# A change to a kernel

A Trainium2 kernel in raw Bass. Each change is traced through the code before it is run; then its result is given, and at the end why.

## The kernel

This version passes the check below. Parts that the changes do not touch are left out, as marked.

~~~python
from contextlib import ExitStack
import concourse.bass as bass
from concourse import mybir
ALU = mybir.AluOpType
ACT = mybir.ActivationFunctionType
F32 = mybir.dt.float32
BF16 = mybir.dt.bfloat16
I16 = mybir.dt.int16
AX_X = mybir.AxisListType.X
P = 128
QMAX = 127.0
SMALLEST_SCALE = 1e-8
MAGIC = 12582912.0
LOW = 0x4200
PAD = 4
STEP = 8
FIRST = 2
SECOND = 5
def adaln_ffn(nc, x, x_first, x_slabs, cond_ctx_bias, taps, w_gate_up, w_down, out):
    N, C, L = x.shape
    CI = P // (2 * STEP)
    GROUPS = C // CI
    INTER = w_down.shape[1]
    assert N == P and CI == 8 and L == 512
    KT = L // P
    JT = -(-INTER // P)
    TAIL = INTER - (JT - 1) * P
    assert w_gate_up.shape == (JT * P, 2, L)
    SPAN = 512 // CI
    SPANS = L // SPAN
    SLOTS = GROUPS * SPANS
    PAIRS = SPANS // 2
    BLOCKS = (SPAN + 2 * PAD) // STEP
    REACH = STEP + 2 * PAD
    BAND = CI * REACH
    NEW = SPAN // STEP
    SLAB_BLOCKS = PAIRS * NEW + 1
    SLAB = SLAB_BLOCKS * N
    HALVES = (slice(0, P // 2), slice(P // 2, P))
# ... lines 40 to 42 left out
    TPG = CI * P
    TILES = C
    PIECES = ((0, 512), (512, 512), (1024, INTER - 1024))
    NP = len(PIECES)
    LAST_PARTS = ((0, 320), (320, L))
    H_BUFS, SG_BUFS, HQ_BUFS, HQT_BUFS, XO_BUFS, YQ_BUFS, WDQ_BUFS = 3, 2, 2, 6, 4, 4, 2
    LAG = 4
    LATE = 8
    W_SLOTS = 10
    LAST_BY_DVE = 864
    LAST = TILES - 1
    ENDING = TILES - 2
    assert ENDING == 30
    FRONT = 8
    with ExitStack() as ctx:
        def sb(name, shape, dt=F32):
            return ctx.enter_context(nc.sbuf_tensor(name, shape, dt))
        def sem(name):
            return ctx.enter_context(nc.semaphore(name))
        xq_mem = sb("xq_mem", [P, C * KT * N], BF16)
        wgu_t = sb("wgu_t", [P, 2, KT, INTER], BF16)
        wd_t = sb("wd_t", [P, JT, L], BF16)
        wd_scale_row = sb("wd_scale_row", [P, L])
        gu_scale_row = sb("gu_scale_row", [P, 2, INTER])
        sg_mem = sb("sg_mem", [P, SG_BUFS * INTER])
        slab0_taps0 = sb("slab0_taps0", [P, BAND + SLAB])
        slab1 = sb("slab1", [P, SLAB])
        y_mem = sb("y_mem", [P, CI * L])
        h_mem = sb("h_mem", [P, H_BUFS * INTER])
        hq_mem = sb("hq_mem", [P, (HQ_BUFS + HQT_BUFS) * (JT * P // 2) + 2 * L])
        yq_mem = sb("yq_mem", [P, YQ_BUFS * L], BF16)
        xo_mem = sb("xo_mem", [P, XO_BUFS * L])
        band_rest = sb("band_rest", [P, (GROUPS - 1) * BAND])
        ident = sb("ident", [P, P])
        ident_bf = sb("ident_bf", [P, P], BF16)
        small_sb = sb("small_sb", [P, N + 2 * C])
        silu_trial = sb("silu_trial", [P, 1])
        ones = nc.const_aps.tensor(1.0, [P, 512], BF16)
        shift = sb("shift", [P, C])
        gu_max = sb("gu_max", [P, JT, 9])
        gu_scale_mem = sb("gu_scale", [P, JT, 3, 4])
        gu_scale = gu_scale_mem[:, :, 0, 0:2]
        gu_inv = sb("gu_inv", [P, JT, 2])
        d_max = sb("d_max", [P, KT])
        d_scale = sb("d_scale", [P, KT])
        d_inv = sb("d_inv", [P, KT])
        y_part = sb("y_part", [P, 2, CI, SPANS // 2])
        y_max = sb("y_max", [P, 2, CI + 1])
        x_scale_mem = sb("x_scale", [P, GROUPS, 3, 4])
        x_inv = sb("x_inv", [P, GROUPS, CI + 1])
        h_max = sb("h_max", [P, C])
        last_tops = sb("last_tops", [P, 2])
        h_scale = sb("h_scale", [P, C])
        h_inv = sb("h_inv", [P, C])
        slab0 = slab0_taps0[:, BAND:]
        slab_words = [slab0, slab1[:, :]]
        slabs = [words.rearrange("p (b n) -> p b n", n=N) for words in slab_words]
        def pair_blocks(k):
            g, i = divmod(k, PAIRS)
            return slabs[g % 2][:, NEW * i:NEW * i + BLOCKS, :]
        def new_words(k):
            i = k % PAIRS
            return slice(N * (NEW * i + (1 if i else 0)), N * (NEW * i + BLOCKS))
        def x_scale_of(i):
            g, c = divmod(i, CI)
            return x_scale_mem[:, g, c // 3, c % 3:c % 3 + 1]
        def band(g):
            words = band_rest[:, BAND * (g - 1):BAND * g] if g else slab0_taps0[:, 0:BAND]
            return words.rearrange("p (c o) -> p c o", c=CI)
        xq_t = xq_mem[:, :].rearrange("p (g k t) -> p g k t", g=GROUPS, k=KT)
        y_early = xq_mem[:, 2 * CI * KT * N:].bitcast(F32)
        y = [(y_early if g == 1 else y_mem[:, :]).rearrange("p (c l) -> p c l", c=CI) for g in range(GROUPS)]
        yq = yq_mem[:, :].rearrange("p (c l) -> p c l", c=YQ_BUFS)
        W_WORDS = 2 * L
        W_LOW = 6
# ... lines 118 to 121 left out
        def low_half(words):
            return words.bitcast(BF16).rearrange("p (l h) -> p h l", h=2)[:, 0, :]
        W_LAST = hq_mem.shape[1] - INTER
        assert W_LAST >= W_WORDS * 5
        wd_in = [slab0[:, INTER * i:INTER * (i + 1)] for i in range(KT - 1)] + [hq_mem[:, W_LAST:]]
        HQ_WORDS = JT * P // 2
        assert 3 * INTER <= SLAB and WDQ_BUFS * HQ_WORDS <= XO_BUFS * L
# ... lines 129 to 132 left out
        hq_t = [hq_mem[:, b * HQ_WORDS:(b + 1) * HQ_WORDS].bitcast(BF16).rearrange("p (j n) -> p j n", n=P)
                for b in range(HQ_BUFS, HQ_BUFS + HQT_BUFS)]
        last_out = sg[(TILES - 2) % SG_BUFS][:, 0:L]
        down_out = hq_mem[:, (HQ_BUFS + HQT_BUFS) * HQ_WORDS:].rearrange("p (b l) -> p b l", b=2)
        xo = xo_mem[:, :].rearrange("p (c l) -> p c l", c=XO_BUFS)
        assert LATE * L <= SLAB and LATE % XO_BUFS == 0
        xo_late = slab0[:, 0:LATE * L].rearrange("p (c l) -> p c l", c=LATE)
        def xo_of(i):
            return xo[:, i % XO_BUFS, :] if i < TILES - LATE else xo_late[:, i - (TILES - LATE), :]
        banks = [ctx.enter_context(nc.psum_tensor(f"bank{i}", [P, 512], F32)) for i in range(8)]
        gate_bank, up_bank, down_bank = banks[0:2], banks[2:4], banks[4:6]
        xq_bank, w_bank = gate_bank, up_bank
        def conv_bank(q):
            return banks[(6, 7, 4, 5)[q % 4] if q < FRONT or q >= 3 * SPANS else (6, 7)[q % 2]]
        def conv_before(q):
            return q - 2 if FRONT + 2 <= q < 3 * SPANS + 2 else q - 4
        BY_ACT = [2, 4, 5] + list(range(8, 18)) + list(range(19, 32, 2))
        BY_DVE = [q for q in range(SLOTS) if q not in BY_ACT]
        def halves(bank):
            return bank[:, :].bitcast(BF16)
        small_in = sem("small_in")
        first_in = sem("first_in")
        second_in = sem("second_in")
        pair_in = [sem(f"pair_in{k}") for k in range(SLOTS // 2)]
        w_tile_in = [sem(f"w_tile_in{s}") for s in range(W_SLOTS)]
        wd_tile_in = [sem(f"wd_tile_in{o}") for o in range(KT)]
        ident_step = sem("ident_step")
        ctx_done = sem("ctx_done")
# ... lines 161 to 168 left out
        y_max_ready = sem("y_max_ready")
        x_scale_ready = sem("x_scale_ready")
        x_inv_ready = sem("x_inv_ready")
        y_rounded = sem("y_rounded")
        yq_ready = sem("yq_ready")
        yq_turned = [sem(f"yq_turned{b}") for b in range(YQ_BUFS)]
        xq_turned = sem("xq_turned")
        xq_copied = sem("xq_copied")
        gu_max_ready = sem("gu_max_ready")
        gu_scale_ready = sem("gu_scale_ready")
        gu_inv_ready = sem("gu_inv_ready")
        w_rounded = sem("w_rounded")
        w_turned = sem("w_turned")
        w_copied = sem("w_copied")
        d_max_ready = sem("d_max_ready")
        d_scale_ready = sem("d_scale_ready")
        d_inv_ready = sem("d_inv_ready")
        d_rounded = sem("d_rounded")
        wdq_ready = sem("wdq_ready")
        wd_turned = [sem(f"wd_turned{b}") for b in range(WDQ_BUFS)]
        wd_row_turned = sem("wd_row_turned")
        wd_row_copied = sem("wd_row_copied")
        pad_zero = sem("pad_zero")
        gate_done = sem("gate_done")
        up_done = sem("up_done")
        gate_scaled = sem("gate_scaled")
        silu_done = sem("silu_done")
        silu_scaled = sem("silu_scaled")
        h_ready = sem("h_ready")
        h_max_ready = sem("h_max_ready")
        h_scale_ready = sem("h_scale_ready")
        h_inv_ready = sem("h_inv_ready")
        last_h_rounded = sem("last_h_rounded")
        last_hq_ready = sem("last_hq_ready")
        last_tops_ready = sem("last_tops_ready")
        last_but_one_ready = sem("last_but_one_ready")
        last_ready = [sem(f"last_ready{part}") for part in range(2)]
        h_rounded = sem("h_rounded")
        hq_ready = sem("hq_ready")
        hq_turned = [sem(f"hq_turned{b}") for b in range(HQT_BUFS)]
        down_done = sem("down_done")
        down_scaled = sem("down_scaled")
        out_ready = sem("out_ready")
# ... lines 212 to 217 left out
        ROW_PARTS = ((0, 4), (4, 8), (8, JT))
        XQ_USES = [("scales", 0, 0), ("scales", 0, 1), ("tokens", 0, 0), ("scales", 1, 0), ("scales", 1, 1),
                   ("scales", 2, 0), ("scales", 2, 1)]
        XQ_BANKS = [gate_bank[0], gate_bank[1], gate_bank[0], gate_bank[1], up_bank[1], down_bank[1], down_bank[0]]
        W_LATE = 6
        BY_PE = 2
        def use(kind, part, m):
            return XQ_USES.index((kind, part, m))
        def xq_bank_of(n):
            return XQ_BANKS[n]
        def w_bank_of(j):
            return w_bank[j % 2] if j < W_LATE else down_bank[j % 2]
        LOOP = 7
        PAIRS_AT = {7: 9, 9: 10, 11: 11}
        FOURS_AT = {17: 3 * PAIRS, 19: 3 * PAIRS + 2}
        CHANNELS_AT = {7: [10, 11], 8: [12, 13], 9: [14, 15]}
        CHANNELS_AT.update({first + i: [c + 2 * i, c + 2 * i + 1]
                            for first, c in ((13, 2 * CI), (22, 3 * CI)) for i in range(CI // 2)})
        LOADS_AT = {7: 10, 9: 11, 11: 12, 13: 13, 15: 14, 17: 15}
        def spans_at(i, by):
            first = 2 * FOURS_AT.get(i, PAIRS_AT.get(i, 0))
            n = 4 if i in FOURS_AT else 2 if i in PAIRS_AT else 0
            return [q for q in range(first, first + n) if q in by]
        def down_bank_of(i):
            return banks[6 + i % 2] if TILES - 3 <= i < TILES - 1 else down_bank[i % 2]
        def conv_bank_free(engine, q):
            if q in BY_ACT:
                engine.wait_ge(conv_copied, BY_ACT.index(q) + 1)
            else:
                engine.wait_ge(y_ready, BY_DVE.index(q) + 1)
        def y_free(engine, g):
            engine.wait_ge(yq_ready, CI * (1 if g == 2 else 3) - BY_PE)
            engine.wait_ge(xq_turned, use("tokens", 0, 0) + 1)
        def rows(j):
            return P if j < JT - 1 else TAIL
        block = ctx.enter_context(nc.Block())
        @block.sync
        def _(sp):
            def load_first():
                sp.dma_start(slab0_taps0[:, 0:BAND + FIRST * N], x_first).then_inc(first_in, 16)
            def load_third():
                words = slice(SECOND * N, BLOCKS * N)
                sp.dma_start(slab0[:, words], x_slabs[0, :, words]).then_inc(pair_in[0], 16)
            def load_pair(k):
                g, i = divmod(k, PAIRS)
                if i == 0 and g == 2:
                    sp.wait_ge(wdq_ready, KT - 1)
                elif i == 0 and g == 3:
                    sp.wait_ge(conv_done, 2 * SPANS)
                words = new_words(k)
                sp.dma_start(slab_words[g % 2][:, words], x_slabs[g, :, words]).then_inc(pair_in[k], 16)
            def load_taps_of_group_1():
                sp.dma_start(band_rest[:, 0:BAND], taps[:, 0:BAND]).then_inc(taps_1_in, 16)
            def load_other_taps():
                sp.dma_start(band_rest[:, BAND:], taps[:, BAND:]).then_inc(taps_rest_in, 16)
            def load_w(j):
                if j >= W_SLOTS:
                    sp.wait_ge(w_turned, j - W_SLOTS + 1)
                sp.dma_start(w_in[j % W_SLOTS], w_gate_up[P * j:P * (j + 1), :, :])\
                    .then_inc(w_tile_in[j % W_SLOTS], 16)
            def load_w_down(o):
                if o == KT - 1:
                    sp.wait_ge(w_turned, 6)
                else:
                    sp.wait_ge(conv_done, SPANS)
                sp.dma_start(wd_in[o], w_down[P * o:P * (o + 1), :]).then_inc(wd_tile_in[o], 16)
            def turn_w_down(o):
                sp.wait_ge(wdq_ready, o + 1)
                sp.dma_start_transpose(wd_t[:, :, P * o:P * (o + 1)], wdq[o % WDQ_BUFS])\
                    .then_inc(wd_turned[o % WDQ_BUFS], 16)
            def turn_yq(n):
                g, c = divmod(n, CI)
                sp.wait_ge(yq_ready, n - BY_PE + 1)
                sp.dma_start_transpose(xq_t[:, g, :, P * c:P * (c + 1)], yq[:, n % YQ_BUFS, :])\
                    .then_inc(yq_turned[n % YQ_BUFS], 16)
            def load_residual(i):
                if i < XO_BUFS:
                    for b in range(WDQ_BUFS):
                        sp.wait_ge(wd_turned[b], 16 * KT // WDQ_BUFS)
                sp.dma_start(xo[:, i % XO_BUFS, :], x[:, i, :]).then_inc(residual_in[i % XO_BUFS], 16)
            def turn_hq(i):
                sp.wait_ge(hq_ready, i + 1)
                if i == 0:
                    sp.wait_ge(pad_zero, WDQ_BUFS + HQ_BUFS)
                if i == TILES - 1:
                    sp.wait_ge(last_hq_ready, 1)
                if i >= HQT_BUFS:
                    sp.wait_ge(down_done, i - HQT_BUFS + 1)
                sp.dma_start_transpose(hq_t[i % HQT_BUFS], hq[i % HQ_BUFS]).then_inc(hq_turned[i % HQT_BUFS], 16)
            def load_late_residuals():
                sp.wait_ge(conv_done, 3 * SPANS)
                sp.dma_start(xo_late, x[:, TILES - LATE:TILES, :]).then_inc(late_residuals_in, 16)
            def store(i):
                if i < TILES - 2:
                    sp.wait_ge(out_ready, i + 1)
                else:
                    sp.wait_ge(last_but_one_ready, 1)
                sp.dma_start(out[:, i, :], xo_of(i))\
                    .then_inc(stored[i % XO_BUFS] if i < TILES - LATE else late_stored, 16)
            def store_end_of_last():
                cols = slice(*LAST_PARTS[1])
                sp.wait_ge(last_ready[1], 1)
                sp.dma_start(out[:, TILES - 1, cols], xo_of(TILES - 1)[:, cols]).then_inc(late_stored, 16)
            def next_residual(i):
                if XO_BUFS <= i < TILES - LATE:
                    sp.wait_ge(stored[i % XO_BUFS], 16 * (i // XO_BUFS))
                    load_residual(i)
# ... lines 325 to 333 left out
            load_w(2)
            load_w(3)
            load_w(4)
            load_pair(5)
            load_w(5)
            load_w(6)
            load_pair(6)
            load_w(7)
            load_w(8)
            load_w(9)
            load_w(10)
            load_pair(7)
            load_w_down(0)
            load_w_down(1)
            load_w_down(2)
            load_w_down(3)
            load_other_taps()
            turn_yq(2)
            turn_yq(3)
            turn_yq(4)
            turn_w_down(0)
            turn_yq(5)
            turn_yq(6)
            turn_w_down(1)
            turn_w_down(2)
            load_pair(8)
            turn_hq(0)
            turn_w_down(3)
            turn_yq(7)
            turn_hq(1)
            load_pair(9)
            turn_hq(2)
            turn_hq(3)
            load_residual(2)
            load_residual(3)
            load_residual(0)
            turn_hq(4)
            load_residual(1)
            turn_yq(8)
            store(0)
            turn_hq(5)
            next_residual(4)
# ... lines 376 to 395 left out
            for b in range(XO_BUFS):
                sp.wait_ge(stored[b], 16 * ((TILES - LATE) // XO_BUFS))
            sp.wait_ge(late_stored, 16 * (LATE + 1))
        @block.gpsimd
        def _(pool):
            pool.memset(ident[:, :], 0.0).then_inc(ident_step, 1)
            pool.memset(ident_bf[:, :], 0.0).then_inc(ident_step, 1)
            pool.wait_ge(ident_step, 2)
            for m in (ident, ident_bf):
                pool.affine_select(out=m[:, :], in_=m[:, :], compare_op=ALU.not_equal, fill=1.0, base=0,
                                   pattern=[[-1, P]], channel_multiplier=1).then_inc(ident_step, 1)
            def round_w(j):
                r = rows(j)
                pool.wait_ge(gu_inv_ready, j + 1)
                for m in range(2):
                    wj = w_in[j % W_SLOTS][0:r, m, :]
                    last = pool.tensor_scalar(wj, wj, gu_inv[0:r, j, m:m + 1], MAGIC + LOW, ALU.mult, ALU.add)
                last.then_inc(w_rounded, 1)
            def convert_down(o):
                pool.wait_ge(d_rounded, o + 1)
                if o >= WDQ_BUFS:
                    pool.wait_ge(wd_turned[o % WDQ_BUFS], 16 * (o // WDQ_BUFS))
                pool.tensor_scalar(wdq[o % WDQ_BUFS][:, 0:INTER], wd_in[o], -MAGIC, 1.0, ALU.add, ALU.mult)\
                    .then_inc(wdq_ready, 1)
            def convert_y(n):
                g, c = divmod(n, CI)
                pool.wait_ge(y_rounded, n + 1)
                if n >= BY_PE + YQ_BUFS:
                    pool.wait_ge(yq_turned[n % YQ_BUFS], 16 * ((n - BY_PE) // YQ_BUFS))
                pool.tensor_scalar(yq[:, n % YQ_BUFS, :], y[g][:, c, :], -MAGIC, 1.0, ALU.add, ALU.mult)\
                    .then_inc(yq_ready, 1)
            for b in range(WDQ_BUFS):
                pool.memset(wdq[b][:, INTER:JT * P], 0.0).then_inc(pad_zero, 1)
            def shift_span(q):
                g, i = divmod(q, SPANS)
                span = y[g][:, :, SPAN * i:SPAN * (i + 1)]
                pool.wait_ge(shift_ready, 1)
                pool.wait_ge(conv_copied, BY_ACT.index(q) + 1)
                pool.tensor_tensor(span, span, shift[:, CI * g:CI * (g + 1)].unsqueeze(2).broadcast_to([P, CI, SPAN]),
                                   ALU.add).then_inc(y_shifted, 1)
            def scale_silu(i, p):
                at, n = PIECES[p]
                s = sg[i % SG_BUFS][:, at:at + n]
                if i == 0:
                    pool.wait_ge(xq_copied, use("scales", p, 1) + 1)
                pool.wait_ge(silu_done, NP * i + p + 1)
                pool.tensor_tensor(s, s, gu_scale_row[:, 1, at:at + n], ALU.mult).then_inc(silu_scaled, 1)
            def add_residual(i):
                if i < TILES - LATE:
                    pool.wait_ge(residual_in[i % XO_BUFS], 16 * (i // XO_BUFS + 1))
                else:
                    pool.wait_ge(late_residuals_in, 16)
                pool.wait_ge(down_scaled, i + 1)
                pool.tensor_tensor(xo_of(i), xo_of(i), down_out[:, i % 2, :], ALU.add).then_inc(out_ready, 1)
            def add_first_of_last():
                cols = slice(*LAST_PARTS[0])
                pool.wait_ge(last_down_scaled, 1)
                pool.tensor_tensor(xo_of(LAST)[:, cols], xo_of(LAST)[:, cols], last_out[:, cols], ALU.add)\
                    .then_inc(last_ready[0], 1)
            def clear_pads():
                pool.wait_ge(w_turned, JT)
                for b in range(HQ_BUFS):
                    pool.memset(hq[b][:, INTER:JT * P], 0.0).then_inc(pad_zero, 1)
# ... lines 459 to 540 left out
        def _(act):
            words = slice(FIRST * N, SECOND * N)
            act.dma_start(slab0[:, words], x_slabs[0, :, words]).then_inc(second_in, 16)
            act.dma_start(small_sb[:, :], cond_ctx_bias).then_inc(small_in, 16)
            act.activation(silu_trial[:, :], ones[:, 0:1], ACT.Silu)
            def copy_span(q):
                g, i = divmod(q, SPANS)
                if g >= 2 and q == min(p for p in BY_ACT if p // SPANS == g):
                    y_free(act, g)
                act.wait_ge(conv_done, q + 1)
                act.activation(y[g][:, :, SPAN * i:SPAN * (i + 1)],
                               conv_bank(q)[:, :].rearrange("p (c l) -> p c l", c=CI), ACT.Copy).then_inc(conv_copied, 1)
            def round_y(n):
                g, c = divmod(n, CI)
                yc = y[g][:, c, :]
                act.wait_ge(x_inv_ready, g + 1)
                act.activation(yc, yc, ACT.Copy, bias=MAGIC + (LOW if n < BY_PE else 0), scale=x_inv[:, g, c:c + 1])\
                    .then_inc(y_rounded, 1)
            def round_down(o):
                act.wait_ge(d_inv_ready, o + 1)
                act.activation(wd_in[o], wd_in[o], ACT.Copy, bias=MAGIC, scale=d_inv[:, o:o + 1])\
                    .then_inc(d_rounded, 1)
            def copy_gate_up(j):
                r = rows(j)
                act.wait_ge(w_turned, j + 1)
                src = w_bank_of(j)[:, :].bitcast(I16).rearrange("p (m k r) -> p m k r", m=2, k=KT)
                act.activation(wgu_t[:, :, :, P * j:P * j + r].rearrange("p m k r -> p (m k) r"),
                               src[:, :, :, 0:r].rearrange("p m k r -> p (m k) r"), ACT.Copy, bias=-float(LOW))\
                    .then_inc(w_copied, 1)
            def copy_xq(n):
                kind, part, m = XQ_USES[n]
                act.wait_ge(xq_turned, n + 1)
                bank = xq_bank_of(n)
                if kind == "scales":
                    first, last = P * ROW_PARTS[part][0], min(P * ROW_PARTS[part][1], INTER)
                    act.activation(gu_scale_row[:, m, first:last], bank[:, 0:last - first], ACT.Copy).then_inc(xq_copied, 1)
                else:
                    act.activation(xq_t[:, 0, :, 2 * P * m:2 * P * (m + 1)],
                                   bank[:, :].bitcast(I16).rearrange("p (k t) -> p k t", k=KT), ACT.Copy,
                                   bias=-float(LOW)).then_inc(xq_copied, 1)
            def copy_down_row():
                act.wait_ge(wd_row_turned, 1)
                act.activation(wd_scale_row[:, :], down_bank[1][:, :], ACT.Copy).then_inc(wd_row_copied, 1)
            def silu(i, p):
                at, n = PIECES[p]
                s = sg[i % SG_BUFS][:, at:at + n]
                act.wait_ge(gate_scaled, NP * i + p + 1)
                act.activation(s, s, ACT.Silu, scale=x_scale_of(i)).then_inc(silu_done, 1)
            def round_h(i):
                hi = h[i % H_BUFS][:, LAST_BY_DVE if i == TILES - 1 else 0:]
                act.wait_ge(h_inv_ready, i + 1)
                act.activation(hi, hi, ACT.Copy, bias=MAGIC, scale=h_inv[:, i:i + 1]).then_inc(h_rounded, 1)
            def convert_h(i):
                act.wait_ge(h_rounded, i + 1)
                if i >= HQ_BUFS:
                    act.wait_ge(hq_turned[(i - HQ_BUFS) % HQT_BUFS], 16 * ((i - HQ_BUFS) // HQT_BUFS + 1))
                first = LAST_BY_DVE if i == TILES - 1 else 0
                act.activation(hq[i % HQ_BUFS][:, first:INTER], h[i % H_BUFS][:, first:], ACT.Copy, bias=-MAGIC)\
                    .then_inc(hq_ready, 1)
            copy_span(2)
            copy_span(4)
            copy_span(5)
            copy_span(8)
# ... lines 604 to 643 left out
            silu(2, 2)
            silu(3, 0)
            round_y(6)
            silu(3, 1)
            copy_span(14)
            copy_span(15)
            round_h(0)
            convert_h(0)
            silu(3, 2)
            silu(4, 0)
            silu(4, 1)
            round_down(3)
            silu(4, 2)
            silu(5, 0)
            round_y(7)
            silu(5, 1)
            round_h(1)
            convert_h(1)
            round_h(2)
            round_h(3)
            copy_down_row()
            convert_h(2)
            convert_h(3)
            copy_span(16)
            copy_span(17)
            round_h(4)
            silu(5, 2)
            silu(6, 0)
            silu(6, 1)
            convert_h(4)
            silu(6, 2)
            round_h(5)
            convert_h(5)
            round_y(8)
            round_y(9)
            for i in range(LOOP, ENDING):
                silu(i, 0)
                silu(i, 1)
                round_h(i - 1)
                for q in spans_at(i, BY_ACT):
                    copy_span(q)
# ... lines 685 to 700 left out
            cols = slice(*LAST_PARTS[0])
            act.wait_ge(last_ready[0], 1)
            act.dma_start(out[:, TILES - 1, cols], xo_of(TILES - 1)[:, cols]).then_inc(late_stored, 16)
        @block.vector
        def _(dve):
            def scale_of(top, scale, top_ready, scale_ready, n):
                dve.wait_ge(top_ready, n)
                dve.tensor_scalar(scale, top, 1.0 / QMAX, SMALLEST_SCALE, ALU.mult, ALU.max).then_inc(scale_ready, 1)
            def inverse_of(scale, inv, scale_ready, inv_ready, n):
                dve.wait_ge(scale_ready, n)
                dve.reciprocal(inv, scale).then_inc(inv_ready, 1)
            def weights_top(j):
                r = rows(j)
                dve.wait_ge(w_tile_in[j % W_SLOTS], 16 * (j // W_SLOTS + 1))
                dve.tensor_reduce(gu_max[0:r, j, 0:2], w_in[j % W_SLOTS][0:r, :, :], AX_X, ALU.max,
                                  apply_absolute_value=True).then_inc(gu_max_ready, 1)
            def weights_scale(j, n):
                for k in range(j, j + n):
                    r = rows(k)
                    dve.wait_ge(gu_max_ready, k + 1)
                    dve.tensor_scalar(gu_scale_mem[0:r, k, :, 0:3], gu_max[0:r, k, :], 1.0 / QMAX, SMALLEST_SCALE,
                                      ALU.mult, ALU.max).then_inc(gu_scale_ready, 1)
            def weights_inverse(j, n):
                r = rows(j)
                dve.wait_ge(gu_scale_ready, j + n)
                dve.reciprocal(gu_inv[0:r, j:j + n, :], gu_scale[0:r, j:j + n, :]).then_inc(gu_inv_ready, n)
            def down_top(o):
                dve.wait_ge(wd_tile_in[o], 16)
                dve.tensor_reduce(d_max[:, o:o + 1], wd_in[o], AX_X, ALU.max,
                                  apply_absolute_value=True).then_inc(d_max_ready, 1)
            def down_scale(o):
                scale_of(d_max[:, o:o + 1], d_scale[:, o:o + 1], d_max_ready, d_scale_ready, o + 1)
            def down_inverse(o):
                inverse_of(d_scale[:, o:o + 1], d_inv[:, o:o + 1], d_scale_ready, d_inv_ready, o + 1)
            def make_shift():
                dve.wait_ge(small_in, 16)
                dve.wait_ge(ctx_done, 1)
                dve.tensor_tensor(shift[:, :], xq_bank[0][:, 0:C], small_sb[:, N + C:N + 2 * C],
                                  ALU.add).then_inc(shift_ready, 1)
            def add_shift(q):
                g, i = divmod(q, SPANS)
                if g >= 2 and q == min(p for p in BY_DVE if p // SPANS == g):
                    y_free(dve, g)
                dve.wait_ge(shift_ready, 1)
                dve.wait_ge(conv_done, q + 1)
                dve.tensor_tensor(y[g][:, :, SPAN * i:SPAN * (i + 1)],
                                  conv_bank(q)[:, :].rearrange("p (c l) -> p c l", c=CI),
                                  shift[:, CI * g:CI * (g + 1)].unsqueeze(2).broadcast_to([P, CI, SPAN]),
                                  ALU.add).then_inc(y_ready, 1)
            def fold_y(q):
                g, i = divmod(q, SPANS)
                for p in (q - 1, q):
                    if p in BY_ACT:
                        dve.wait_ge(y_shifted, BY_ACT.index(p) + 1)
                    else:
                        dve.wait_ge(y_ready, BY_DVE.index(p) + 1)
                dve.tensor_reduce(y_part[:, g % 2, :, i // 2:i // 2 + 1], y[g][:, :, SPAN * (i - 1):SPAN * (i + 1)],
                                  AX_X, ALU.max, apply_absolute_value=True).then_inc(y_part_ready, 1)
            def group_top(g):
                dve.wait_ge(y_part_ready, SPANS // 2 * (g + 1))
                dve.tensor_reduce(y_max[:, g % 2, 0:CI], y_part[:, g % 2, :, :], AX_X, ALU.max).then_inc(y_max_ready, 1)
            def group_scale(g):
                scale_of(y_max[:, g % 2, :], x_scale_mem[:, g, :, 0:3], y_max_ready, x_scale_ready, g + 1)
            def group_inverse(g):
                inverse_of(x_scale_mem[:, g, :, 0:3], x_inv[:, g, :], x_scale_ready, x_inv_ready, g + 1)
            def scale_gate(i, p):
                at, n = PIECES[p]
                if i == 0:
                    dve.wait_ge(xq_copied, use("scales", p, 1) + 1)
                if i >= SG_BUFS:
                    dve.wait_ge(h_ready, NP * (i - SG_BUFS) + p + 1)
                dve.wait_ge(gate_done, NP * i + p + 1)
                dve.tensor_tensor(sg[i % SG_BUFS][:, at:at + n], gate_bank[(NP * i + p) % 2][:, 0:n], gu_scale_row[:, 0, at:at + n],
                                  ALU.mult).then_inc(gate_scaled, 1)
            def multiply_up(i, p):
                at, n = PIECES[p]
                if i >= H_BUFS:
                    dve.wait_ge(hq_ready, i - H_BUFS + 1)
                else:
                    dve.wait_ge(w_turned, W_LOW + (INTER * i + at + n - 1) // W_WORDS + 1)
                dve.wait_ge(up_done, NP * i + p + 1)
                dve.wait_ge(silu_scaled, NP * i + p + 1)
                dve.scalar_tensor_tensor(h[i % H_BUFS][:, at:at + n], up_bank[(NP * i + p) % 2][:, 0:n], x_scale_of(i),
                                         sg[i % SG_BUFS][:, at:at + n], ALU.mult, ALU.mult).then_inc(h_ready, 1)
            def token_top(i):
                dve.wait_ge(h_ready, NP * (i + 1))
                dve.tensor_reduce(h_max[:, i:i + 1], h[i % H_BUFS], AX_X, ALU.max, apply_absolute_value=True)\
                    .then_inc(h_max_ready, 1)
            def last_top(part, first, end):
                dve.wait_ge(h_ready, NP * LAST + end)
                at, to = PIECES[first][0], sum(PIECES[end - 1])
                dve.tensor_reduce(last_tops[:, part:part + 1], h[LAST % H_BUFS][:, at:to], AX_X, ALU.max,
                                  apply_absolute_value=True).then_inc(last_tops_ready, 1)
            def join_last_tops():
                dve.wait_ge(last_tops_ready, 2)
                dve.tensor_reduce(h_max[:, LAST:TILES], last_tops[:, :], AX_X, ALU.max).then_inc(h_max_ready, 1)
            def token_scale(i):
                scale_of(h_max[:, i:i + 1], h_scale[:, i:i + 1], h_max_ready, h_scale_ready, i + 1)
            def token_inverse(i):
                inverse_of(h_scale[:, i:i + 1], h_inv[:, i:i + 1], h_scale_ready, h_inv_ready, i + 1)
            def token_scales(i):
                token_top(i)
                token_scale(i)
                token_inverse(i)
            def scale_down(i):
                if i == 0:
                    dve.wait_ge(wd_row_copied, 1)
                if i >= 2:
                    dve.wait_ge(out_ready, i - 1)
                dve.wait_ge(down_done, i + 1)
                dve.scalar_tensor_tensor(down_out[:, i % 2, :], down_bank_of(i)[:, :], h_scale[:, i:i + 1],
                                         wd_scale_row[:, :], ALU.mult, ALU.mult).then_inc(down_scaled, 1)
            def group_scales(g):
                group_top(g)
                group_scale(g)
                group_inverse(g)
            def last_round():
                hi = h[LAST % H_BUFS][:, 0:LAST_BY_DVE]
                dve.wait_ge(h_inv_ready, TILES)
                dve.tensor_scalar(hi, hi, h_inv[:, LAST:TILES], MAGIC, ALU.mult, ALU.add).then_inc(last_h_rounded, 1)
            def last_convert():
                dve.wait_ge(hq_turned[(LAST - HQ_BUFS) % HQT_BUFS], 16 * ((LAST - HQ_BUFS) // HQT_BUFS + 1))
                dve.wait_ge(last_h_rounded, 1)
                dve.tensor_scalar(hq[LAST % HQ_BUFS][:, 0:LAST_BY_DVE], h[LAST % H_BUFS][:, 0:LAST_BY_DVE], -MAGIC, 1.0,
                                  ALU.add, ALU.mult).then_inc(last_hq_ready, 1)
            def finish_last_but_one():
                i = TILES - 2
                dve.wait_ge(late_residuals_in, 16)
                dve.wait_ge(down_scaled, i + 1)
                dve.tensor_tensor(xo_of(i), xo_of(i), down_out[:, i % 2, :], ALU.add).then_inc(last_but_one_ready, 1)
            def scale_last(part):
                cols = slice(*LAST_PARTS[part])
                dve.wait_ge(last_down_done, part + 1)
                dve.scalar_tensor_tensor(last_out[:, cols], gate_bank[part][:, 0:cols.stop - cols.start],
                                         h_scale[:, LAST:TILES], wd_scale_row[:, cols], ALU.mult, ALU.mult)\
                    .then_inc(last_down_scaled, 1)
            def add_last_part():
                cols = slice(*LAST_PARTS[1])
                dve.wait_ge(last_down_scaled, 2)
                dve.tensor_tensor(xo_of(LAST)[:, cols], xo_of(LAST)[:, cols], last_out[:, cols], ALU.add)\
                    .then_inc(last_ready[1], 1)
# ... lines 842 to 1020 left out
        def _(pe):
            def conv_pair(k):
# ... lines 1023 to 1027 left out
                if k == PAIRS:
                    pe.wait_ge(taps_1_in, 16)
                elif k == 2 * PAIRS:
                    pe.wait_ge(taps_rest_in, 16)
                if k >= 2:
# ... lines 1033 to 1037 left out
                for b in range(BLOCKS):
# ... lines 1039 to 1044 left out
                    for q, half in zip((2 * k, 2 * k + 1), HALVES):
                        out_span = conv_bank(q)[:, :].rearrange("p (c l) -> p c l", c=CI)
                        last = pe.matmul(out_span[:, :, lo:hi], pair_blocks(k)[half, b, :],
                                         band(g)[half, :, lo - at:hi - at],
                                         start=(b == 0), stop=(b == BLOCKS - 1), skip_group_check=True)
                        if b == BLOCKS - 1:
                            last.then_inc(conv_done, 1)
            def turn_gate_up(j):
                r = rows(j)
                pe.wait_ge(w_rounded, j + 1)
                if W_LATE <= j < W_LATE + 2:
                    conv_bank_free(pe, FRONT - 2 + j - W_LATE)
                elif j >= 2:
                    pe.wait_ge(w_copied, j - 1)
                dst = halves(w_bank_of(j)).rearrange("p (m k r) -> p m k r", m=2, k=KT)
                for m in range(2):
                    for k in range(KT):
                        last = pe.transpose(dst[:, m, k, 0:r], low_half(w_in[j % W_SLOTS][0:r, m, P * k:P * (k + 1)]),
                                            ident_bf[0:r, 0:r])
                last.then_inc(w_turned, 1)
            def spread(bank, column, n):
                for t in range(n):
                    last = pe.transpose(bank[:, P * t:P * (t + 1)], column(t).broadcast_to([P, P]), ident[:, :])
                return last
            def turn_xq(n):
                kind, part, m = XQ_USES[n]
                if n >= use("scales", 2, 0):
                    pe.wait_ge(w_copied, JT - 1 + n - use("scales", 2, 0))
                elif xq_bank_of(n) is up_bank[1]:
                    pe.wait_ge(w_copied, W_LATE)
                elif n >= 2:
                    pe.wait_ge(xq_copied, n - 1)
                elif n == 0:
                    pe.wait_ge(shift_ready, 1)
                bank = xq_bank_of(n)
                if kind == "scales":
                    first, last = ROW_PARTS[part]
                    pe.wait_ge(gu_scale_ready, last)
                    for j in range(first, last):
                        r = rows(j)
                        turned = pe.transpose(bank[:, P * (j - first):P * (j - first) + r],
                                              gu_scale[0:r, j, m:m + 1].broadcast_to([r, P]), ident[0:r, 0:r])
                    turned.then_inc(xq_turned, 1)
                else:
                    pe.wait_ge(y_rounded, BY_PE)
                    dst = halves(bank).rearrange("p (k c n) -> p k c n", k=KT, c=2)
                    for k in range(KT):
                        for c in range(2):
                            last = pe.transpose(dst[:, k, c, :], low_half(y[0][:, c, P * k:P * (k + 1)]),
                                                ident_bf[:, :])
                    last.then_inc(xq_turned, 1)
            def turn_down_row():
                pe.wait_ge(d_scale_ready, KT)
                pe.wait_ge(xq_copied, use("scales", 2, 0) + 1)
                spread(down_bank[1], lambda t: d_scale[:, t:t + 1], KT).then_inc(wd_row_turned, 1)
            def run_empty(bank, n, width=P):
                for _ in range(n):
                    pe.matmul(bank[:, 0:width], ones[:, 0:P], ones[:, 0:width], start=True, stop=True)
            def multiply_ctx():
                pe.wait_ge(small_in, 16)
                pe.matmul(xq_bank[0][:, 0:C], small_sb[:, 0:N], small_sb[:, N:N + C], start=True, stop=True)\
                    .then_inc(ctx_done, 1)
            def gate_or_up(i, m, p):
                bank, done, free = ((gate_bank, gate_done, gate_scaled), (up_bank, up_done, h_ready))[m]
                at, cols = PIECES[p]
                n = NP * i + p
                if n >= 2:
                    pe.wait_ge(free, n - 1)
                elif m:
                    pe.wait_ge(w_copied, W_LATE - 1 + n)
                    if n == 1:
                        pe.wait_ge(xq_copied, use("scales", 1, 1) + 1)
                else:
                    pe.wait_ge(xq_copied, use(("tokens", "scales")[n], n, 0) + 1)
                if i < BY_PE:
                    pe.wait_ge(xq_copied, use("tokens", 0, 0) + 1)
                    pe.wait_ge(w_copied, ROW_PARTS[p][1])
                elif p == 0:
                    pe.wait_ge(yq_turned[i % YQ_BUFS], 16 * ((i - BY_PE) // YQ_BUFS + 1))
                g, c = divmod(i, CI)
                for k in range(KT):
                    last = pe.matmul(bank[n % 2][:, 0:cols], xq_t[:, g, k, P * c:P * (c + 1)],
                                     wgu_t[:, m, k, at:at + cols], start=(k == 0), stop=(k == KT - 1))
                last.then_inc(done, 1)
            def down(i):
                pe.wait_ge(hq_turned[i % HQT_BUFS], 16 * (i // HQT_BUFS + 1))
                if i == 0:
                    for b in range(WDQ_BUFS):
                        pe.wait_ge(wd_turned[b], 16 * KT // WDQ_BUFS)
                    pe.wait_ge(xq_copied, use("scales", 2, 1) + 1)
                elif i == 1:
                    pe.wait_ge(wd_row_copied, 1)
                elif i < TILES - 3:
                    pe.wait_ge(down_scaled, i - 1)
                for tile, first in FOURS_AT.items():
                    if i + LAG in (tile, tile + 1):
                        conv_bank_free(pe, 2 * first + 2 + i % 2)
                if TILES - 3 <= i:
                    conv_bank_free(pe, SLOTS - 4 + i % 2)
                for j in range(JT):
                    r = rows(j)
                    last = pe.matmul(down_bank_of(i)[:, :], hq_t[i % HQT_BUFS][0:r, j, :], wd_t[0:r, j, :],
                                     start=(j == 0), stop=(j == JT - 1))
                last.then_inc(down_done, 1)
            def down_last(part):
                i = TILES - 1
                at, to = LAST_PARTS[part]
                if part == 0:
                    pe.wait_ge(hq_turned[i % HQT_BUFS], 16 * (i // HQT_BUFS + 1))
                    pe.wait_ge(gate_scaled, NP * TILES)
                for j in range(JT):
                    r = rows(j)
                    last = pe.matmul(gate_bank[part][:, 0:to - at], hq_t[i % HQT_BUFS][0:r, j, :],
                                     wd_t[0:r, j, at:to], start=(j == 0), stop=(j == JT - 1))
                last.then_inc(last_down_done, 1)
            run_empty(conv_bank(3), 7, 512)
            pe.wait_ge(ident_step, 4)
# ... lines 1162 to 1177 left out
            turn_xq(2)
            conv_pair(6)
            turn_gate_up(4)
            turn_gate_up(5)
            gate_or_up(0, 0, 0)
            gate_or_up(0, 1, 0)
            turn_xq(3)
            turn_xq(4)
            turn_gate_up(6)
            turn_gate_up(7)
            conv_pair(7)
            turn_gate_up(8)
            turn_gate_up(9)
            gate_or_up(0, 0, 1)
            turn_gate_up(10)
            gate_or_up(0, 1, 1)
            turn_xq(5)
            turn_xq(6)
            gate_or_up(0, 0, 2)
            gate_or_up(1, 0, 0)
            turn_down_row()
            gate_or_up(1, 0, 1)
            gate_or_up(1, 0, 2)
            gate_or_up(0, 1, 2)
            gate_or_up(1, 1, 0)
            gate_or_up(2, 0, 0)
            gate_or_up(2, 0, 1)
            gate_or_up(1, 1, 1)
            gate_or_up(2, 0, 2)
            gate_or_up(3, 0, 0)
            gate_or_up(1, 1, 2)
            gate_or_up(3, 0, 1)
            gate_or_up(3, 0, 2)
            gate_or_up(2, 1, 0)
            gate_or_up(2, 1, 1)
            gate_or_up(4, 0, 0)
            gate_or_up(2, 1, 2)
            gate_or_up(4, 0, 1)
            gate_or_up(4, 0, 2)
            gate_or_up(3, 1, 0)
            gate_or_up(3, 1, 1)
# ... lines 1219 to 1273 left out
def kernel(x, cond_128, fside_S_0, L0_cond_weight, L0_cond_c_weight, L0_ffn_w_gate, L0_ffn_w_up, L0_ffn_w_down):
# ... lines 1275 to 1295 left out
    arrays = {
# ... lines 1297 to 1299 left out
        "cond_ctx_bias": np.concatenate((np.asarray(cond_128).T, np.asarray(L0_cond_c_weight).T,
                                         np.broadcast_to(np.asarray(fside_S_0), (128, c))), axis=1),
        "taps": np.ascontiguousarray(taps[:, 1:].reshape(128, -1)),
        "w_gate_up": np.concatenate((w_gate_up, np.zeros((-len(w_gate_up) % 128, 2, length), w_gate_up.dtype))),
# ... lines 1304 to 1306 left out
    args = [nc.dram_tensor(n, a.shape, mybir.dt.from_np(a.dtype), kind="ExternalInput").ap() for n, a in arrays.items()]
    out = nc.dram_tensor("out", arrays["x"].shape, F32, kind="ExternalOutput").ap()
    adaln_ffn(nc, *args, out)
    r = run_bass_kernel_spmd(nc, [arrays], core_ids=[0])
    return r.results[0]["out"]
~~~

## The check

Each version is built for the chip and then run in the instruction-level simulator with its race detector on. The run must end, and the outputs must be finite and agree with the reference within bounds. A version can fail by a data race, a semaphore race, a deadlock, NaN or inf, wrong values, a read of memory that it has not written, or a refusal by the build. The simulator fills memory that was never written with NaN and refuses most reads of bytes that still belong to an earlier tile. The race detector takes semaphore waits and drains, with what follows from them, as order. Queue order serves between TensorE's matmuls and transposes, except in the row-tile case below; on another engine it does not order a compute instruction's write after an earlier compute instruction's read, whatever the distance. It also counts as data races, when nothing orders them, two engines on one PSUM bank and 32-partition quadrant, reads included; two matmuls from different row tiles of one tiling mode into one bank and quadrant; and two Pool instructions in which different Q7 cores both read or both write the same 16 partitions, the cores being counted from each operand's start partition. A wait on an engine's compute instruction covers its earlier compute instructions. Most reads of SBUF or PSUM bytes last written under another tensor's name are refused, padding included.

## Change 1, to the kernel above

~~~diff
--- before.py
+++ after.py
@@ -77,6 +77,7 @@
         ident_bf = sb("ident_bf", [P, P], BF16)
         small_sb = sb("small_sb", [P, N + 2 * C])
         silu_trial = sb("silu_trial", [P, 1])
+        wd_scale_turned = sb("wd_scale_turned", [KT, P])
         ones = nc.const_aps.tensor(1.0, [P, 512], BF16)
         shift = sb("shift", [P, C])
         gu_max = sb("gu_max", [P, JT, 9])
@@ -188,6 +189,7 @@
         wd_turned = [sem(f"wd_turned{b}") for b in range(WDQ_BUFS)]
         wd_row_turned = sem("wd_row_turned")
         wd_row_copied = sem("wd_row_copied")
+        wd_row_in = sem("wd_row_in")
         pad_zero = sem("pad_zero")
         gate_done = sem("gate_done")
         up_done = sem("up_done")
@@ -285,6 +287,10 @@
                 sp.wait_ge(wdq_ready, o + 1)
                 sp.dma_start_transpose(wd_t[:, :, P * o:P * (o + 1)], wdq[o % WDQ_BUFS])\
                     .then_inc(wd_turned[o % WDQ_BUFS], 16)
+            def spread_down_row():
+                sp.wait_ge(wd_row_copied, 1)
+                row = wd_scale_turned[:, :].unsqueeze(0).broadcast_to([P, KT, P])
+                sp.dma_start(wd_scale_row[:, :].rearrange("p (t q) -> p t q", t=KT), row).then_inc(wd_row_in, 16)
             def turn_yq(n):
                 g, c = divmod(n, CI)
                 sp.wait_ge(yq_ready, n - BY_PE + 1)
@@ -580,7 +586,7 @@
                                    bias=-float(LOW)).then_inc(xq_copied, 1)
             def copy_down_row():
                 act.wait_ge(wd_row_turned, 1)
-                act.activation(wd_scale_row[:, :], down_bank[1][:, :], ACT.Copy).then_inc(wd_row_copied, 1)
+                act.activation(wd_scale_turned[:, :], down_bank[1][0:KT, 0:P], ACT.Copy).then_inc(wd_row_copied, 1)
             def silu(i, p):
                 at, n = PIECES[p]
                 s = sg[i % SG_BUFS][:, at:at + n]
@@ -804,7 +810,7 @@
                 token_inverse(i)
             def scale_down(i):
                 if i == 0:
-                    dve.wait_ge(wd_row_copied, 1)
+                    dve.wait_ge(wd_row_in, 16)
                 if i >= 2:
                     dve.wait_ge(out_ready, i - 1)
                 dve.wait_ge(down_done, i + 1)
@@ -1062,10 +1068,6 @@
                         last = pe.transpose(dst[:, m, k, 0:r], low_half(w_in[j % W_SLOTS][0:r, m, P * k:P * (k + 1)]),
                                             ident_bf[0:r, 0:r])
                 last.then_inc(w_turned, 1)
-            def spread(bank, column, n):
-                for t in range(n):
-                    last = pe.transpose(bank[:, P * t:P * (t + 1)], column(t).broadcast_to([P, P]), ident[:, :])
-                return last
             def turn_xq(n):
                 kind, part, m = XQ_USES[n]
                 if n >= use("scales", 2, 0):
@@ -1096,7 +1098,7 @@
             def turn_down_row():
                 pe.wait_ge(d_scale_ready, KT)
                 pe.wait_ge(xq_copied, use("scales", 2, 0) + 1)
-                spread(down_bank[1], lambda t: d_scale[:, t:t + 1], KT).then_inc(wd_row_turned, 1)
+                pe.transpose(down_bank[1][0:KT, 0:P], d_scale[:, :], ident[:, :]).then_inc(wd_row_turned, 1)
             def run_empty(bank, n, width=P):
                 for _ in range(n):
                     pe.matmul(bank[:, 0:width], ones[:, 0:P], ones[:, 0:width], start=True, stop=True)
~~~

### Trace

1. The hunks, in order.
 - SBUF: new `wd_scale_turned`, shape [KT, P] = [4, 128] F32, 512 bytes per partition.
 - Semaphores: new `wd_row_in`.
 - Sync block: new function `spread_down_row`. It waits on `wd_row_copied`, then issues a DMA from `wd_scale_turned` (broadcast to [128, 4, 128]) into `wd_scale_row`, incrementing `wd_row_in` by 16.
 - `copy_down_row` (ScalarE): the output becomes `wd_scale_turned`, the input `down_bank[1][0:KT, 0:P]`; it still increments `wd_row_copied`.
 - `scale_down` (VectorE): at i == 0 the wait moves from `wd_row_copied >= 1` to `wd_row_in >= 16`.
 - PE: `spread` is removed.
 - `turn_down_row`: four broadcast transposes become one transpose of `d_scale` [128, 4] into `down_bank[1][0:4, 0:128]`.

2. Space. Do 512 more bytes fit? INTER is not printed, but JT is 11, since `turn_gate_up(10)` is the last and `ROW_PARTS` ends at JT, so INTER is at most 1408. With 1408, the large buffers per partition are:
 - xq 32768, wgu 22528, wd_t 11264, wd_scale_row 2048, gu_scale_row 11264, sg 11264;
 - slab0 with taps 17408, slab1 16896, y 16384, h 16896;
 - hq 26624, yq 4096, xo 8192, band_rest 1536, identities 768, small 768.
 These come to 200704 bytes, and the little tensors and the ones constant add under 4 KiB. The Trainium skill's SBUF page gives about 208 KiB usable, 212992 bytes. The printed allocations therefore leave more than 5 KiB, and 512 bytes fits.

3. The new transpose. `pe.transpose(down_bank[1][0:KT, 0:P], d_scale[:, :], ident[:, :])` has input [128, 4], identity [128, 128] and output [4, 128]. Every operand starts at partition 0 and is fp32, and 128 output columns are 512 bytes, within one bank. Row t of the output is column t of `d_scale` over the 128 partitions. Is all of `d_scale` written? `pe.wait_ge(d_scale_ready, KT)` waits for all four `down_scale(o)`, each writing one column over 128 partitions. It closes there.

4. Is the bank free? `XQ_BANKS[5]` is `down_bank[1]`, and use index 5 is ("scales", 2, 0). `pe.wait_ge(xq_copied, use("scales", 2, 0) + 1)` waits for 6, so the ScalarE read of that bank has finished before the transpose writes it. Later, `down(1)` waits on `wd_row_copied >= 1` before overwriting the bank. That count still comes from the ScalarE read of the bank, so this order survives.

5. The new ScalarE copy. `act.activation(wd_scale_turned[:, :], down_bank[1][0:KT, 0:P], ACT.Copy)` reads four partitions by 128 columns, exactly what the transpose wrote, after `wd_row_turned >= 1`. Shapes match at [4, 128], and PSUM in with SBUF out is legal for ScalarE. `wd_row_copied` reaches 1.

6. The removed `spread`. Its one printed use was in `turn_down_row`, and that use is gone. No printed line names it any longer.

7. Who now writes `wd_scale_row`? Before, `copy_down_row` wrote it. After the change the only writer is the DMA in `spread_down_row`, on
 `sp.dma_start(wd_scale_row[:, :].rearrange("p (t q) -> p t q", t=KT), row).then_inc(wd_row_in, 16)`.
 That line sits inside a function body and is emitted only if the Sync block calls it. Where is the call?

8. The Sync program's printed run goes `turn_w_down(2)`, `load_pair(8)`, `turn_hq(0)`, `turn_w_down(3)`, `turn_yq(7)`, `turn_hq(1)` and on to `next_residual(4)`. No call to `spread_down_row()` is among them. Could one sit in the parts left out, lines 325 to 333 and 376 to 395? The function is new, so any call must be an added line of the diff. No hunk adds one.

9. The hunk headers test this. The added lines so far are 1 + 1 + 4 = 6 after the `@@ -285,6 +287,10 @@` hunk. The next header is `@@ -580,7 +586,7 @@`, an offset of 6. Nothing is inserted between old lines 291 and 580, which cover the whole rest of the Sync block. The following headers, `-804 +810` and `-1062 +1068`, keep the offset of 6. So the call does not exist anywhere, and the DMA is never issued.

10. Semaphore values by hand. `wd_row_in` starts at 0. Its only increment is the 16 in the uncalled function, so it stays at 0. On VectorE, `scale_down(0)` executes `dve.wait_ge(wd_row_in, 16)`, and 0 never reaches 16. VectorE stops there and issues nothing after it.

11. Is `scale_down(0)` really in the program, given that VectorE's call list is left out? The printed `store(0)` in Sync waits on `out_ready >= 1`. `out_ready` comes only from `add_residual`, which waits on `down_scaled >= i + 1`, and the printed increment of `down_scaled` is in `scale_down`. With i = 0, this points to `scale_down(0)`.

12. What follows from the stop? `down_scaled` stays 0, `add_residual(0)` on Pool cannot finish, and `store(0)` on Sync waits. On PE, `down(2)` waits for `down_scaled >= 1` and stops too. The run cannot end.

13. Would another failure come earlier? The read of `wd_scale_row`, now unwritten, lies behind the wait that never passes, so no unwritten read happens. Before the stop, the new accesses are the transpose and the copy, ordered in steps 3 to 5. The broadcast source pattern of the DMA never reaches the builder as a DMA, so its legality does not come into play.

14. Weighing. The new transpose and copy hold. The fault is that `wd_row_in` has a waiter and no issued increment, and it is certain on every schedule. The forecast is a hang at `scale_down(0)`, seen as a deadlock with VectorE, Pool, PE and Sync waiting.

Verdict before the run: it deadlocks (chance of passing: 2 in 100).

### Result

The version deadlocked.

~~~text
DeadlockException: Deadlock detected!
simulate(): machine quiescent with 43 timeline(s) still parked — deadlock:
  core 0 I-1027: parked on SemWait { wait: SyncWait { sync_type: semaphore, id: 173, ant_name: Some("gate_scaled"), wait_mode: sem_ge_imm, wait_value: Some(21), wait_reg: None }, receive_overhead_ns: 8 }
  core 0 I-130: parked on SemWait { wait: SyncWait { sync_type: semaphore, id: 147, ant_name: Some("yq_ready"), wait_mode: sem_ge_imm, wait_value: Some(7), wait_reg: None }, receive_overhead_ns: 0 }
  core 0 I-1663: parked on SemWait { wait: SyncWait { sync_type: semaphore, id: 169, ant_name: Some("wd_row_in"), wait_mode: sem_ge_imm, wait_value: Some(16), wait_reg: None }, receive_overhead_ns: 11 }
  core 0 I-3195: parked on SemWait { wait: SyncWait { sync_type: semaphore, id: 195, ant_name: Some("down_scaled"), wait_mode: sem_ge_imm, wait_value: Some(1), wait_reg: None }, receive_overhead_ns: 29 }
[cut]
~~~

## Trying a fix

Steps 8 to 10 found it: the message's `wd_row_in` wait for 16 is `scale_down(0)`; `down_scaled` at 1 follows. A repair can call `spread_down_row()` before `turn_yq(8)`, whose `yq_ready` 7 is parked. Its source also steps partitions in dim 1, which step 13 passed over.

~~~diff
--- before.py
+++ after.py
@@ -290,6 +290,7 @@
             def spread_down_row():
                 sp.wait_ge(wd_row_copied, 1)
-                row = wd_scale_turned[:, :].unsqueeze(0).broadcast_to([P, KT, P])
-                sp.dma_start(wd_scale_row[:, :].rearrange("p (t q) -> p t q", t=KT), row).then_inc(wd_row_in, 16)
+                for t in range(KT):
+                    row = wd_scale_turned[t:t + 1, :].broadcast_to([P, P])
+                    sp.dma_start(wd_scale_row[:, P * t:P * (t + 1)], row).then_inc(wd_row_in, 16)
             def turn_yq(n):
                 g, c = divmod(n, CI)
@@ -370,4 +371,5 @@
             load_pair(9)
             turn_hq(2)
+            spread_down_row()
             turn_hq(3)
             load_residual(2)
@@ -811,5 +813,5 @@
             def scale_down(i):
                 if i == 0:
-                    dve.wait_ge(wd_row_in, 16)
+                    dve.wait_ge(wd_row_in, 16 * KT)
                 if i >= 2:
                     dve.wait_ge(out_ready, i - 1)
~~~

`turn_hq(2)` needs `convert_h(2)`, which ScalarE issues after `copy_down_row()`, so the new call adds no circular wait. Four DMAs raise `wd_row_in` to 64, the count VectorE now awaits. By the Trainium skill's DMA page, partitions come from dim 0 alone; each source now keeps to one partition. The remaining risk is whether a zero partition step in SBUF builds and is read as a broadcast. A pass is more likely than not. Chance of passing: 72 in 100.

The patched version was refused by the build.

~~~text
ValueError: Cannot broadcast partition dimension for SBTensorHandle or PSumTensorHandle
  line 1313, in kernel: adaln_ffn(nc, *args, out)
  line 256, in adaln_ffn: @block.sync
  line 373, in _: spread_down_row()
  line 293, in spread_down_row: row = wd_scale_turned[t:t + 1, :].broadcast_to([P, P])
~~~

### A second try, on top of the first

The first try's call is now reached, but its patch fell short: the build stops before any run. The message names line 293, `row = wd_scale_turned[t:t + 1, :].broadcast_to([P, P])`. `wd_scale_turned` is SBUF and its dim 0 is the partition, which the builder will not broadcast from 1 to P. Cutting the row into four sources kept that broadcast, which change 1 also had in its `broadcast_to([P, KT, P])`. A repair has to repeat a source outside SBUF. The corner `out[0:KT, LAST, 0:P]` is DRAM and is stored finally only by ScalarE after `last_ready[0]`. The [4, 128] scales can go there first. The four reads must wait for that write, so `wd_row_in` reaches 16, then 80.

~~~diff
--- before.py
+++ after.py
@@ -290,6 +290,8 @@
             def spread_down_row():
                 sp.wait_ge(wd_row_copied, 1)
+                sp.dma_start(out[0:KT, LAST, 0:P], wd_scale_turned[:, :]).then_inc(wd_row_in, 16)
+                sp.wait_ge(wd_row_in, 16)
                 for t in range(KT):
-                    row = wd_scale_turned[t:t + 1, :].broadcast_to([P, P])
+                    row = out[t:t + 1, LAST, 0:P].broadcast_to([P, P])
                     sp.dma_start(wd_scale_row[:, P * t:P * (t + 1)], row).then_inc(wd_row_in, 16)
             def turn_yq(n):
@@ -813,5 +815,5 @@
             def scale_down(i):
                 if i == 0:
-                    dve.wait_ge(wd_row_in, 16 * KT)
+                    dve.wait_ge(wd_row_in, 16 * (KT + 1))
                 if i >= 2:
                     dve.wait_ge(out_ready, i - 1)
~~~

The broadcast source is now DRAM, where dim 0 is no partition. The write's 16 is awaited before the reads are issued, so their four increments follow that wait; VectorE awaits all 80. The final store of the corner follows `last_ready[0]`, hence `last_down_scaled`, hence VectorE's wait, so it cannot pass the reads. No space is added. The risk is a refusal to read an output tensor or to broadcast its rows; a pass is likely. Chance of passing: 82 in 100.

The patched version passed the check.

The run confirms that the call, the copy through `out` and the count of 80 let the program end with right values; it was not run on a chip. The deadlock is cured and the single transpose kept. Sync now waits for a DRAM write before `turn_hq(3)`. "A repair has to repeat a source outside SBUF" is false: the removed `spread` repeated SBUF columns through TensorE. That change 1 also had the refused broadcast was not shown: the dim it repeated was the new one that `unsqueeze(0)` put in front. That nothing else stores to the corner of `out`, and that `scale_down(0)` precedes `scale_last(0)` on VectorE, rests on left-out lines.

## Why change 1 failed

The rule comes from the code: a wait is met only by increments that are issued. Before the change, `scale_down(0)` waited on `wd_row_copied`, which the ScalarE copy into `wd_scale_row` raised itself, so the writer and the signal were one instruction.

The uncalled helper hid a second fault. By the builder's message in the first try, the partition dimension of an SBUF or PSUM tensor cannot be broadcast. Change 1's own form, with `unsqueeze(0)`, was never built as a DMA. It steps SBUF partitions in a later dim, which the Trainium skill's DMA page says mis-addresses. A DRAM source has no partition dimension, so its row may be repeated.

The remaining printed wait, `gate_scaled` 21 = 3*6+2+1, is likely `silu(6, 2)`, behind VectorE's missing `scale_gate`.

A chip would be harmed too: VectorE would wait for ever, since no issued instruction raises `wd_row_in`.

The trace in hindsight. The forecast was right, by the right cause. Steps 8 to 10 decided it.

Step 12 makes a false statement: "`store(0)` on Sync waits". In the printed order `turn_yq(8)` precedes `store(0)`, and I-130 shows Sync parked before it, so `store(0)` is never reached.

Step 11 inferred the presence of `scale_down(0)` in left-out lines from `store(0)`; I-1663 settles it. Step 13 set the broadcast DMA aside as never issued, which holds for change 1. A call alone would still have left that source to mend, since it steps partitions in a later dim; the patched version repeats rows of DRAM instead.

To carry over. When a change adds a helper that holds a semaphore's only increment and moves a wait to it, find the call that emits the helper; where lines are left out, hunk-header offsets can show that no call was added. Then judge the helper's body as well, since code that was never emitted was never checked.
